# A change to a kernel

A Trainium2 kernel in raw Bass. Each change is traced through the code before it is run; then its result is given, and at the end why.

## The inputs

From the reference program:

~~~python
kernel_name = 'mk_gps_d1_gnn_r8_096f5d'
~~~

The reference program's inputs, by name, type and shape:

~~~text
x: float32 [1250, 512]
src: int32 [40000]
dst: int32 [40000]
L0_gnn_gate_W: float32 [512, 4]
L0_gnn_gate_b: float32 [4]
L0_gnn_Wl: float32 [4, 2, 512, 512]
L0_gnn_bl: float32 [4, 2, 512]
L0_gnn_Wr: float32 [4, 2, 512, 512]
L0_mix_ln1_g: float32 [2, 512]
L0_mix_ln1_b: float32 [2, 512]
L0_mix_ln2_g: float32 [2, 512]
L0_mix_ln2_b: float32 [2, 512]
L0_mix_Wq: float32 [2, 512, 512]
L0_mix_bq: float32 [2, 512]
L0_mix_Wk: float32 [2, 512, 512]
L0_mix_bk: float32 [2, 512]
L0_mix_Wv: float32 [2, 512, 512]
L0_mix_bv: float32 [2, 512]
L0_mix_Wo: float32 [2, 512, 512]
L0_mix_bo: float32 [2, 512]
L0_mix_proj: float32 [2, 256, 64]
L0_mix_W1: float32 [2, 512, 2048]
L0_mix_b1: float32 [2, 2048]
L0_mix_W2: float32 [2, 2048, 512]
L0_mix_b2: float32 [2, 512]
~~~

## The kernel

This version passes the check below. Parts that the changes do not touch are left out, as marked.

~~~python
from contextlib import ExitStack
import numpy as np
import concourse.bass as bass
from concourse import mybir
F32 = mybir.dt.float32
F32R = mybir.dt.float32r
F16 = mybir.dt.float16
BF16 = mybir.dt.bfloat16
I32 = mybir.dt.int32
ACT = mybir.ActivationFunctionType
ALU = mybir.AluOpType
X = mybir.AxisListType.X
MAX_REDUCE = bass.bass_isa.ReduceOp.max
# ... lines 14 to 19 stand in the diff
CE = 125
NC = E // CE
CQ, CR = 4, NC // 4
DG = 50
NG = N // DG
GW = DG * T
ROUND = 1.5 * 2 ** 23
BANKS = 5
SPAN = 2 * P
PIECES = N // SPAN
assert BANKS * DG == SPAN
# ... lines 31 to 38 left out
EXPERTS = 4
DEPTH, HEADS, DH, M = 2, 8, 64, 256
PAIRS = HEADS // 2
VW = DH + 1
# ... lines 43 to 65 left out
def stage_index_and_count(nc, m, x, src, dst, xn_dram):
# ... lines 67 to 69 left out
    with ExitStack() as ctx:
        def sb(name, shape, dt=F32):
            return ctx.enter_context(nc.sbuf_tensor(name, shape, dt))
        def sem(name):
            return ctx.enter_context(nc.semaphore(name))
        def early(name, shape, dt, offset):
            return nc.alloc_sbuf_tensor_at(name, shape, dt, offset=m.at_xnT + offset)
        row_hot = nc.alloc_sbuf_tensor_at("row_hot", [CE, NC, P], BF16, offset=m.at_parts)
        x_in = nc.alloc_sbuf_tensor_at("x_in", [P, T, D], F32, offset=m.at_adjT + 2 * T * SPAN * 4)
# ... lines 79 to 85 left out
        assert 7 * EDGES + GW * 4 <= K * N * 4 and T * D * 4 <= 3 * T * SPAN * 4
# ... lines 87 to 97 left out
        group_hi = sb("group_hi", [CR, NG])
        cand = sb("cand", [CR, 2, CQ, NG])
        ends = sb("ends", [CR, 2, NG])
        ends_all = sb("ends_all", [CR, 2, NG])
        rng = sb("rng", [1, 6, NG])
        shift_i = sb("shift_i", [P, NG], I32)
        off_squared = sb("off_squared", [CE, 2, ROW_BLOCK, P], BF16)
        key_hot = sb("key_hot", [CE, 2, HALF, GW], BF16)
# ... lines 106 to 112 stand in the diff
        ends_local, ends_global, ranges_ready, xn_stored = sem("ends_local"), sem("ends_global"), sem("ranges_ready"), sem("xn_stored")
        keys_ready, rows_ready, hots_ready, slots_free = sem("keys_ready"), sem("rows_ready"), sem("hots_ready"), sem("slots_free")
        group_counted, banks_free, zeroed = sem("group_counted"), sem("banks_free"), sem("zeroed")
        def decode(eng, g):
            entry = eng.value_load(m.ranges[0:1, bass.ds(g, 1)], min_val=0, max_val=(1 << 24) - 1)
            return entry & LO, ((entry >> LO_BITS) & TURNS_LESS) + 1, entry >> (LO_BITS + LOOP_BITS)
        def first_chunk(lo, j):
            return nc.s_assert_within(lo + j * ROUND_CHUNKS, 0, NC - ROUND_CHUNKS, skip_runtime_bounds_check_because="lo + rounds * ROUND_CHUNKS <= NC")
        xv = x.rearrange("(t p) d -> p t d", p=P)
        H = T // 2
        with nc.Block() as block:
            @block.sync
# ... lines 125 to 134 stand in the diff
                pool.memset(m.ident[:], 0.0).then_inc(ident_cleared, 1)
                pool.wait_ge(ident_cleared, 1)
                pool.affine_select(out=m.ident[:], in_=m.ident[:], compare_op=ALU.not_equal, fill=1.0,
                                   base=0, pattern=[[-1, 128]], channel_multiplier=1).then_inc(consts_made, 1)
                pool.memset(m.ones[:], 1.0).then_inc(consts_made, 1)
                pool.memset(m.eps_col[:], LN_EPS).then_inc(consts_made, 1)
                pool.iota(chunk_i[:], pattern=[[CR, CQ]], base=1, channel_multiplier=1).then_inc(consts_made, 1)
                pool.iota(group_i[:], pattern=[[DG, NG]], base=0, channel_multiplier=0).then_inc(consts_made, 1)
                pool.iota(shift_i[:], pattern=[[-GW, NG]], base=0, channel_multiplier=0).then_inc(consts_made, 1)
# ... lines 144 to 153 stand in the diff
                    nc.scalar.activation(m.adjT[:, bass.ds(turn, 1), :, bank * DG:(bank + 1) * DG].rearrange("p o s d -> p (o s) d"),
                                         m.ps[0:P, bank, 0:GW].rearrange("p (d s) -> p s d", s=T),
                                         ACT.Copy).then_inc(banks_free, 1)
                act.sem_inc(banks_free, BANKS)
                act.sem_inc(rows_ready, ROW_BLOCKS_DVE)
                act.wait_ge(consts_made, 7)
                act.wait_ge(edges_copied, 1)
                for bank in range(BANKS):
# ... lines 162 to 186 left out
            def _(vec):
                nc.vector.memset(zeros[:], 0.0).then_inc(zeroed, 1)
                vec.wait_ge(consts_made, 7)
                vec.wait_ge(edges_loaded, 32)
# ... lines 191 to 222 left out
                vec.wait_ge(ends_global, 1)
# ... lines 224 to 263 left out
                        at = first_chunk(lo, j)
                        vec.wait_ge(keys_ready, turn * BANKS + bank + 1)
                        for half in range(2):
                            vec.wait_ge(slots_free, (before + j) * 2 + half + 1)
                            for b in range(HALF):
                                last = nc.vector.tensor_scalar(key_hot[:, half, b, :], m.hot[0:CE, :],
                                                               group_key[:, bank, bass.ds(at + half * HALF + b, 1)], None, ALU.is_equal)
                            last.then_inc(hots_ready, 1)
# ... lines 272 to 279 stand in the diff
                with vec.Fori(1, GROUP_TURNS) as turn:
                    for bank in range(BANKS):
                        key_hots(turn, bank)
            @block.tensor
            def _(pe):
                def count_group(turn, bank):
                    acc = m.ps[0:P, bank, 0:GW]
                    lo, rounds, before = decode(pe, turn * BANKS + bank)
                    pe.wait_ge(banks_free, turn * BANKS + bank + 1)
                    nc.tensor.matmul(acc, zeros[:, 0:P], zeros[:], start=True, stop=False)
                    with pe.Fori(0, rounds) as j:
                        at = first_chunk(lo, j)
                        pe.wait_ge(rows_ready, ((at + ROUND_CHUNKS - 1) >> ROW_BLOCK_BITS) + 1)
                        for half in range(2):
                            pe.wait_ge(hots_ready, (before + j) * 2 + half + 1)
                            for b in range(HALF):
                                last = nc.tensor.matmul(acc, row_hot[:, bass.ds(at + half * HALF + b, 1), :].rearrange("p o n -> p (o n)"),
                                                        key_hot[:, half, b, :], start=False, stop=False)
                            last.then_inc(slots_free, 1)
                    nc.tensor.matmul(acc[:, 0:2], zeros[:, 0:P], zeros[:, 0:2], start=False, stop=True).then_inc(group_counted, 1)
                pe.sem_inc(slots_free, 2)
                pe.wait_ge(consts_made, 7)
# ... lines 302 to 310 left out
                for t in range(T):
# ... lines 312 to 314 left out
                    for k in range(K):
                        last = nc.tensor.transpose(m.ps[:, 5 + t % 3, k * P:(k + 1) * P], m.xn[:, t, k * 128:(k + 1) * 128],
# ... lines 317 to 321 left out
def stage_gates_and_first_sum(nc, m, gate_W, gate_b, adj_dram, Wl, Wr):
    with ExitStack() as ctx:
        def sb(name, shape, dt=F32):
            return ctx.enter_context(nc.sbuf_tensor(name, shape, dt))
        def sem(name):
            return ctx.enter_context(nc.semaphore(name))
        gw = sb("gw", [128, K, EXPERTS])
        gb = sb("gb", [P, EXPERTS])
        lg = sb("lg", [P, T, EXPERTS])
        top = sb("top", [P, T])
        total = sb("total", [P, T])
        gates = sb("gates", [P, EXPERTS, T])
        rank = sb("rank", [P, EXPERTS, T])
        beats = sb("beats", [P, EXPERTS, T])
        deg_part = sb("deg_part", [P, N])
        inv_row = sb("inv_row", [128, N])
# ... lines 338 to 352 left out
        xn_high = sem("xn_high")
        adj_stored = sem("adj_stored")
        GATES_AT = 64
        SUMS = [(f, chunk) for f in range(K) for chunk in CHUNKS]
        RING = 4
        with nc.Block() as block:
            @block.sync
            def _(sp):
# ... lines 361 to 367 stand in the diff
            @block.tensor
            def _(pe):
                pe.wait_ge(gate_loaded, 32)
                for t in range(T):
                    for k in range(K):
                        last = nc.tensor.matmul(m.ps[0:P, 3, GATES_AT + t * EXPERTS:GATES_AT + (t + 1) * EXPERTS], m.xnT[:, k, tile(t)], gw[:, k, :],
                                                start=(k == 0), stop=(k == K - 1))
                last.then_inc(gate_summed, 1)
                n = 0
                for f in range(K):
                    for c0, cn in CHUNKS:
# ... lines 379 to 389 left out
                        for s in range(T):
                            last = nc.tensor.matmul(m.ps[:, 4 + n % RING, 0:cn].rearrange("p (q d) -> p q d", d=SPAN),
                                                    m.xn[:, s, f * 128:(f + 1) * 128], m.adjT[:, c0 // SPAN:(c0 + cn) // SPAN, s, :], start=(s == 0), stop=(s == T - 1))
# ... lines 393 to 413 left out
            def _(vec):
                nc.vector.tensor_reduce(deg_part[:].rearrange("p (q d) -> p q d", d=SPAN), m.adjT[:].rearrange("p q s d -> p q d s"), X, ALU.add)\
# ... lines 416 to 418 left out
                nc.vector.tensor_tensor(lg[:], m.ps[0:P, 3, GATES_AT:GATES_AT + T * EXPERTS].rearrange("p (t e) -> p t e", e=EXPERTS),
                                        gb[:].unsqueeze(1).to_broadcast([P, T, EXPERTS]), ALU.add)
# ... lines 421 to 423 left out
                nc.vector.tensor_tensor(lg[:], lg[:], top[:].unsqueeze(2).to_broadcast([P, T, EXPERTS]), ALU.subtract)\
# ... lines 425 to 444 left out
                def gates_and_ranks():
# ... lines 446 to 450 left out
                    for e in range(EXPERTS):
                        nc.vector.tensor_tensor(gates[:, e, :], lg[:, :, e], total[:], ALU.mult)
                    vec.drain()
                    for e in range(EXPERTS):
                        rest = [f for f in range(EXPERTS) if f != e]
# ... lines 456 to 477 left out
def stage_experts(nc, m, x, Wl, bl, Wr, xn_dram, adj_dram, g_dram, u_dram, gnn_dram):
    G_RING, U_RING = 4, 3
    NC3 = len(CHUNKS)
    HN = K * NC3
    LAST = EXPERTS - 1
    ORDER = (("first", 0), ("first", 1), ("second", 0), ("first", 2), ("second", 1), ("second", 2))
    with ExitStack() as ctx:
        def sb(name, shape, dt=F32):
            return ctx.enter_context(nc.sbuf_tensor(name, shape, dt))
# ... lines 487 to 493 stand in the diff
        BLOCK_BYTES, G_BYTES = K * D * 4, T * D * 4
        at_h = -(-nc.sbuf_base // 64) * 64
        at_g = at_h + 2 * 2 * K * CHUNKS[0][1] * 4
        at_w1 = at_g + 4 * BLOCK_BYTES
        at_land = at_w1 + 4 * BLOCK_BYTES
        assert at_land <= m.at_landing
        at_land = m.at_landing
        at_w1 = at_land - 4 * BLOCK_BYTES
        at_g = at_w1 - 4 * BLOCK_BYTES
        assert at_g + 4 * G_BYTES <= at_land + LAND * BLOCK_BYTES and 2 * G_BYTES >= 4 * BLOCK_BYTES
        def place(name, shape, dt, offset):
            return nc.alloc_sbuf_tensor_at(name, shape, dt, offset=offset)
        hT = place("hT", [128, 2, 2, K, CHUNKS[0][1]], F32R, at_h)
# ... lines 507 to 522 stand in the diff
        assert at_kp + 4 * K * D * 4 >= at_g + 2 * G_BYTES
        assert m.at_xm + T * D * 4 <= at_g
        bl1_loaded, bl1_turned, bl1_ready, bl2_loaded, bl2_used = (
            sem("bl1_loaded"), sem("bl1_turned"), sem("bl1_ready"), sem("bl2_loaded"), sem("bl2_used"))
        landed = m.landed
        w_high, w_split = sem("e_high"), sem("e_split")
        h_summed, h_exact, h_high, h_low = sem("h_summed"), sem("h_exact_ready"), sem("h_high"), sem("h_low")
# ... lines 530 to 535 stand in the diff
        g_high, g_low, out_summed, out_read, out_added = (
            sem("g_high"), sem("g_low"), sem("out_summed"), sem("out_read"), sem("out_added"))
        TILES = [range(*c) for c in GROUPS3]
        with nc.Block() as block:
            @block.sync
            def _(sp):
                def load_block(n):
                    W, layer = (Wl, Wr)[n % 2], n // 2 % 2
                    if n >= LAND:
                        sp.wait_ge(w_split, n - LAND + 1)
                    sp.dma_start(landing[:, n % LAND], W[n // 4, layer].rearrange("(k p) n -> p k n", p=128)).then_inc(landed[n % LAND], 16)
# ... lines 547 to 567 stand in the diff
                load_block(3)
                for e in range(EXPERTS):
                    if e:
                        sp.wait_ge(bl2_used, e)
                    sp.dma_start(bl2[:], bl[e, 1].partition_broadcast(P)).then_inc(bl2_loaded, 16)
                    if e < LAST:
                        load_block(4 * e + 4)
                        load_block(4 * e + 5)
                    store(e, 0)
                    if e == LAST:
                        sp.wait_ge(h_summed, EXPERTS * HN)
                        for n in range(2):
                            sp.wait_ge(g_stored[n], 16 * (T // 2) + 16)
                        for t in range(G_RING):
# ... lines 582 to 586 left out
                    else:
                        load_counts(0)
                        for t in range(G_RING, T):
                            load_g(0, t)
                    store(e, 2)
                for n in range(2):
                    sp.wait_ge(g_stored[n], 16 * (EXPERTS * T // 2) + 16)
                    sp.wait_ge(u_stored[n], 16 * (EXPERTS * T // 2) + 16)
                for e in range(EXPERTS):
                    if e == LAST:
                        sp.wait_ge(out_summed, LAST * T)
                        sp.dma_start(m.mix_landing[:], m.first_mixer_block.rearrange("(k p) n -> p k n", p=128)).then_inc(m.mix_landed, 16)
                    if e == 1:
                        at = 0
                        for c in m.mixer_cols:
# ... lines 602 to 619 stand in the diff
                    c0, cn = CHUNKS[c]
                    for f in range(K):
                        n = c * K + f
                        if n >= 4:
                            pe.wait_ge(h_exact, e * HN + (n - 3))
                        for source, wt in ((MEAN, 0), (XN, 1)):
                            for k in range(K):
                                last = emit_split_product(nc, m.ps[:, n % 4, 0:cn],
# ... lines 628 to 642 left out
                pe.wait_ge(bl1_loaded, EXPERTS * 16)
                nc.tensor.transpose(m.ps[:, 0, 0:EXPERTS * K], bl1_rows[:], m.ident[0:EXPERTS * K, 0:EXPERTS * K]).then_inc(bl1_turned, 1)
                pe.wait_ge(bl1_ready, 1)
                with pe.Fori(0, EXPERTS) as e:
# ... lines 647 to 655 left out
                def counts_times_g(e, half, exact):
                    for t in range(T):
                        pe.wait_ge(adj_loaded[t // 2], 16)
                        pe.wait_ge(out_read, e * T + (t + 1))
                        for s in range(T):
                            counts = adj[:, t // 2, s, tile(t % 2)]
# ... lines 662 to 668 left out
                with pe.Fori(0, EXPERTS // 2) as pair:
# ... lines 670 to 677 left out
            def _(act):
# ... lines 679 to 692 left out
                def stage_g(e, c):
                    for t in TILES[c]:
                        act.wait_ge(g_summed, e * T + (t + 1))
                        act.wait_ge(g_stored[t % 2], e * (16 * T // 2) + 16 * (t // 2 + 1))
                        nc.scalar.activation(staged[:, t % 2, 0], m.ps[0:P, 4 + t % 2 * 2, :], ACT.Copy).then_inc(g_staged, 1)
                def split_g(e, t):
                    n = e * T + t
                    act.wait_ge(g_loaded[n % G_RING], 16 * (n // G_RING + 1))
                    nc.scalar.activation(g[e % 2][:, 0, t, :], g_in[:, n % G_RING], ACT.Copy).then_inc(g_high, 1)
                def expert(e, last):
                    weight_high(2, e)
                    weight_high(3, e)
                    for layer, c in ORDER:
                        if layer == "first":
                            hidden(e, c)
                        else:
                            stage_g(e, c)
                            if last and c == 1:
                                for t in range(T):
                                    split_g(0, t)
                        if (layer, c) == ("first", 2) and not last:
# ... lines 714 to 719 stand in the diff
                weight_high(0, 0)
                weight_high(1, 0)
                with act.Fori(0, LAST) as e:
                    expert(e, False)
                expert(LAST, True)
                for e in range(1, EXPERTS):
                    if e >= 2:
                        act.wait_ge(out_summed, (e - 1) * T)
# ... lines 728 to 730 left out
            def _(pool):
# ... lines 732 to 736 left out
                def expert(e, last):
                    weight_low(2, e)
                    weight_low(3, e)
                    for c, (c0, cn) in enumerate(CHUNKS):
                        for f in range(K):
                            n = c * K + f
                            pool.wait_ge(h_high, e * HN + (n + 1))
                            pool.tensor_tensor(hT[:, c % 2, 1, f, 0:cn], tmp[:, n % 2, 0:cn], hT[:, c % 2, 0, f, 0:cn].bitcast(F32),
                                               ALU.subtract).then_inc(h_low, 1)
# ... lines 746 to 751 stand in the diff
                    expert(e, False)
                expert(LAST, True)
                for e in range(EXPERTS):
                    for t in range(T):
                        n = e * T + t
                        pool.wait_ge(g_high, n + 1)
                        pool.tensor_tensor(g[e % 2][:, 1, t, :], g_in[:, n % G_RING], g[e % 2][:, 0, t, :].bitcast(F32),
                                           ALU.subtract).then_inc(g_low, 1)
            @block.vector
            def _(vec):
                for n in range(2):
                    vec.wait_ge(w_high, n + 1)
# ... lines 764 to 769 stand in the diff
                with vec.Fori(0, EXPERTS) as e:
                    for layer, c in ORDER:
                        c0, cn = CHUNKS[c]
                        if layer == "first":
                            for f in range(K):
                                n = c * K + f
                                vec.wait_ge(h_exact, e * HN + (n + 1))
                                nc.vector.tensor_copy(hT[:, c % 2, 0, f, 0:cn], tmp[:, n % 2, 0:cn]).then_inc(h_high, 1)
                        else:
                            if c == 0:
                                vec.wait_ge(bl2_loaded, e * 16 + 16)
                            for t in TILES[c]:
                                vec.wait_ge(u_summed, e * T + (t + 1))
                                vec.wait_ge(u_stored[t % 2], e * (16 * T // 2) + 16 * (t // 2 + 1))
                                nc.vector.tensor_tensor(staged[:, t % 2, 1], m.ps[0:P, 4 + t % 2 * 2 + 1, :], bl2[:], ALU.add)\
# ... lines 785 to 787 left out
                for e in range(EXPERTS):
                    for t in range(T):
                        n = e * T + t
                        vec.wait_ge(out_summed, n + 1)
                        vec.wait_ge(u_loaded[n % U_RING], 16 * (n // U_RING + 1))
                        nc.vector.scalar_tensor_tensor(o[:, t % 2, :], m.ps[0:P, t % 2, :], m.inv_col[:, t:t + 1], u_in[:, n % U_RING],
                                                       ALU.mult, ALU.add).then_inc(out_read, 1)
                        vec.drain()
# ... lines 796 to 802 stand in the diff
                                vec.wait_ge(m.xm_loaded, 16)
                            nc.vector.bn_stats(m.mixer_stats[:, t, :], m.xm[:, t, :])
def stage_mixer(nc, m, w, gnn_dram):
    WQ, WK, WV, WO = range(4)
    QUARTERS = FF // D
    BLOCKS = 4 + 2 * QUARTERS
    W1 = [4 + 2 * b for b in range(QUARTERS)]
    W2 = [5 + 2 * b for b in range(QUARTERS)]
# ... lines 811 to 813 left out
    xm = m.xm
    with ExitStack() as ctx:
        def sb(name, shape, dt=F32):
            return ctx.enter_context(nc.sbuf_tensor(name, shape, dt))
        def sem(name):
            return ctx.enter_context(nc.semaphore(name))
# ... lines 820 to 846 left out
        SLOT_BYTES, KP_BYTES = 2 * K * D * 4, T * D * 4
        at_y = -(-nc.sbuf_base // 64) * 64
        at_qk = at_y + 2 * K * N * 4
        at_v = m.at_mix
        at_o = at_v + V_BYTES
        at_kp = at_o + KP_BYTES
        assert at_qk + 2 * K * N * 4 <= m.at_xm and at_kp + 2 * KP_BYTES <= nc.sbuf_top
        assert 2 * SLOT_BYTES + K * D * 4 <= 2 * KP_BYTES and 2 * SLOT_BYTES <= V_BYTES + KP_BYTES and SLOT_BYTES <= V_BYTES
# ... lines 855 to 861 stand in the diff
        kp = place("kp", [P, 2, T, D], F32, at_kp)
        landing = m.mix_landing
        v = place("v", [P, T, HEADS, VW], F32, at_v)
        o = place("o", [P, T, D], F32, at_o)
        z = o
        squares = [place(f"squares{n}", [128, N], F32, at_o + n * (T * D * 4 // PAIRS // 32 * 32)) for n in range(PAIRS)]
        assert T * D * 4 // PAIRS // 32 * 32 >= N * 4
        slots = [place(f"wslot{n}", [128, 2, K, D], F32R, (at_kp if n < 2 else at_v) + n % 2 * SLOT_BYTES) for n in range(4)]
# ... lines 870 to 906 left out
        with nc.Block() as block:
            @block.sync
            def _(sp):
                for i in range(DEPTH):
# ... lines 911 to 913 left out
                    for n, a in enumerate(blocks):
# ... lines 915 to 920 left out
                        if n == WQ:
                            pv = w["proj"][i].rearrange("(a p) d -> p a d", p=128)
                            if i:
                                sp.wait_ge(proj_turned, i)
                            for c in range(2):
                                sp.dma_start(proj[:, :, c, :], pv).then_inc(proj_loaded, 16)
                            if i:
                                sp.wait_ge(b2_added, i * T)
                            for j, r in enumerate(("bv", "bo", "b2")):
# ... lines 930 to 936 stand in the diff
                    return slots[SLOT[n]]
                def turn_rows(i, half, g):
                    t0, t1 = GROUPS3[g]
                    pe.wait_ge(z_ready, i * 2 * T + (half * T + t1))
                    for k in range(K):
                        n = g * K + k
                        if n >= 4:
                            pe.wait_ge(exact_ready, i * SPLITS + (turn_split(half, n - 4) + 1))
# ... lines 945 to 1220 left out
            def _(vec):
# ... lines 1222 to 1230 left out
                vec.wait_ge(m.xm_loaded, 16)
                def norm_group(i, half, g):
                    t0, t1 = GROUPS3[g]
                    if half:
                        for t in range(t0, t1):
                            nc.vector.bn_stats(st[:, t, :], xm[:, t, :])
# ... lines 1237 to 1243 left out
                    for t in range(t0, t1):
                        nc.vector.tensor_scalar(z[:, t, :], xm[:, t, :], mv[:, t, 0:1], rstd[:, t:t + 1],
# ... lines 1246 to 1253 left out
                with vec.Fori(0, DEPTH) as i:
# ... lines 1255 to 1281 left out
                    for b in ATTENTION:
                        jk, jf = keys_of(b), features_of(b)
                        for s in range(T + 2):
# ... lines 1285 to 1303 left out
                            if b >= 0 and 0 <= t < T and (t % OUT_TILES == OUT_TILES - 1 or t == T - 1):
# ... lines 1305 to 1307 left out
                                ov = m.ps[0:P, 4 + group % 2, 0:n * 2 * VW].rearrange("p (t h c) -> p t h c", h=2, c=VW)
                                nc.vector.reciprocal(rden[:, group % 2, 0:n, :], ov[:, :, :, DH])
                                vec.drain()
                                nc.vector.tensor_tensor(o[:, t0:t + 1, 2 * b * DH:(2 * b + 2) * DH].rearrange("p t (h c) -> p t h c", h=2),
                                                        ov[:, :, :, 0:DH],
# ... lines 1313 to 1324 left out
                    for g, (t0, t1) in enumerate(GROUPS3):
                        if g == 2:
                            split_group(i, 1, 0)
                        for t in range(t0, t1):
                            vec.wait_ge(wo_summed, i * T + (t + 1))
                            nc.vector.tensor_tensor(xm[:, t, :], xm[:, t, :], m.ps[0:P, 6 + t % 2, :], ALU.add).then_inc(wo_added, 1)
                        vec.drain()
                        norm_group(i, 1, g)
                    def hidden_high(b, c):
                        c0, cn = CHUNKS[c]
                        for f in range(K):
                            n = b * HQ + c * K + f
                            split_high(i, hidden_split(n), hT[:, 0, f, c0:c0 + cn], cn)
                            if n < T:
                                nc.vector.tensor_tensor(xm[:, n, :], xm[:, n, :], rows[:, 2, :], ALU.add).then_inc(b2_added, 1)
# ... lines 1340 to 1342 left out
                    for b in range(QUARTERS):
# ... lines 1344 to 1347 left out
                        for t in range(T):
                            vec.wait_ge(ff_summed, i * FT_ALL + (b * T + t + 1))
                            nc.vector.tensor_tensor(xm[:, t, :], xm[:, t, :], m.ps[0:P, t % 2, :], ALU.add).then_inc(ff_added, 1)
                            if b == QUARTERS - 1:
                                vec.drain()
                                nc.vector.bn_stats(st[:, t, :], xm[:, t, :])
                        vec.drain()
            @block.gpsimd
            def _(pool):
# ... lines 1357 to 1362 left out
                pool.wait_ge(m.xm_loaded, 16)
                for i in range(DEPTH):
# ... lines 1365 to 1369 left out
                    for t in range(T):
                        pool.tensor_tensor(xm[:, t, :], xm[:, t, :], rows[:, 1, :], ALU.add).then_inc(bo_added, 1)
# ... lines 1372 to 1400 left out
def stage_shift_unit(nc, m, out):
    MARK, SHL, SHR, LO, DIGITS, OUT = 0, 39, 40, 64, 16, 128
    WIDE = OUT + 2 * DIGITS
    with ExitStack() as ctx:
        def sb(name, shape, dt=F32):
            return ctx.enter_context(nc.sbuf_tensor(name, shape, dt))
        def sem(name):
            return ctx.enter_context(nc.semaphore(name))
        y = m.xm
        ln = nc.alloc_sbuf_tensor_at("ln", [P, T, D], F32, offset=m.at_xm + T * D * 4)
# ... lines 1411 to 1432 left out
        hot = sb("hot2", [P, T, 2, DIGITS])
        counts_made, var_ready, std_made = sem("counts_made"), sem("var_ready2"), sem("std_made2")
        ln_ready, wide_ready, narrow_ready, out_stored = (
            sem("ln_ready"), sem("wide_ready"), sem("narrow_ready"), sem("out_stored"))
        ov = out.rearrange("(t p) d -> p t d", p=P)
        with nc.Block() as block:
            @block.sync
            def _(sp):
# ... lines 1441 to 1450 stand in the diff
                pool.iota(count_i[:, 1], pattern=[[1, DIGITS]], base=0, channel_multiplier=0).then_inc(counts_made, 1)
                for t in range(T):
                    pool.wait_ge(ln_ready, t + 1)
                    pool.tensor_tensor(ln[:, t, WIDE:], ln[:, t, WIDE:], y[:, t, WIDE:], ALU.add).then_inc(wide_ready, 1)
            @block.scalar
            def _(act):
                act.wait_ge(var_ready, 1)
                nc.scalar.activation(std[:], mv[:, :, 1], ACT.Sqrt, bias=m.eps_col[0:P, :]).then_inc(std_made, 1)
            @block.vector
            def _(vec):
                v = nc.vector
                vec.wait_ge(counts_made, 2)
                v.tensor_copy(down[:], count_i[:, 0])
                v.tensor_copy(up[:], count_i[:, 1])
                vec.wait_ge(m.gnn_loaded, 16)
                for t in range(T):
                    v.tensor_tensor(y[:, t, :], y[:, t, :], m.gnn[:, t, :], ALU.add)
                vec.drain()
                emit_norm_stats(nc, vec, std_made, var_ready, 1, y, st, mv, rstd, std)
                for t in range(T):
                    v.tensor_scalar(ln[:, t, :], y[:, t, :], mv[:, t, 0:1], rstd[:, t:t + 1], ALU.subtract, ALU.mult).then_inc(ln_ready, 1)
                vec.drain()
                v.scalar_tensor_tensor(first[:].rearrange("p t a d -> p t (a d)"), ln[:, :, LO:LO + 3 * DIGITS], 0.5,
                                       ln[:, :, LO:LO + 3 * DIGITS], ALU.is_gt, ALU.bypass)
                for n, c in enumerate((MARK, SHL, SHR)):
                    v.tensor_scalar(flag[:, n, :], ln[:, :, c], 0.5, None, ALU.is_gt)
# ... lines 1477 to 1516 left out
                    v.tensor_tensor(hot[:, :, a, :], up[:].unsqueeze(1).to_broadcast([P, T, DIGITS]),
                                    nibble[:, a, :].unsqueeze(2).to_broadcast([P, T, DIGITS]), ALU.is_equal)
                vec.drain()
                for a in range(2):
                    v.tensor_tensor(hot[:, :, a, :], hot[:, :, a, :], amp[:].unsqueeze(2).to_broadcast([P, T, DIGITS]), ALU.mult)
                vec.drain()
                v.tensor_tensor(ln[:, :, OUT:OUT + 2 * DIGITS], ln[:, :, OUT:OUT + 2 * DIGITS],
                                hot[:].rearrange("p t a d -> p t (a d)"), ALU.add)
# ... lines 1525 to 1535 stand in the diff
            return ctx.enter_context(nc.sbuf_tensor(name, shape, dt))
        m = OnChip()
        m.ps = ctx.enter_context(nc.psum_tensor("ps", [128, 8, 512], F32))
        m.ident = sb("ident", [128, 128])
        m.ones = sb("ones", [128, 128])
        m.eps_col = sb("eps_col", [128, 1])
        m.inv_col = sb("inv_col", [P, T])
        m.gate = sb("gate", [P, EXPERTS, T])
# ... lines 1544 to 1551 left out
        m.gnn_stored = ctx.enter_context(nc.semaphore("gnn_stored"))
        m.gnn_loaded = ctx.enter_context(nc.semaphore("gnn_loaded"))
        m.xm_loaded = ctx.enter_context(nc.semaphore("xm_loaded"))
        m.at_landing = nc.sbuf_top // 32 * 32 - LAND * K * D * 4
        m.landing = nc.alloc_sbuf_tensor_at("landing_blocks", [128, LAND, K, D], F32, offset=m.at_landing)
        with ExitStack() as graph:
            def gsb(name, shape, dt=F32):
                return graph.enter_context(nc.sbuf_tensor(name, shape, dt))
            m.at_parts = -(-nc.sbuf_base // 32) * 32
            m.parts = gsb("parts", [128, 2, 2, K, N], F32R)
            with ExitStack() as counting:
# ... lines 1563 to 1572 stand in the diff
                m.hot = csb("hot", [P, GW], F16)
                m.ranges = csb("ranges", [1, NG], I32)
                stage_index_and_count(nc, m, a["x"], a["src"], a["dst"], xn_dram)
                stage_gates_and_first_sum(nc, m, a["L0_gnn_gate_W"], a["L0_gnn_gate_b"], adj_dram, a["L0_gnn_Wl"], a["L0_gnn_Wr"])
            nc.disable_value_cache = True
            stage_experts(nc, m, a["x"], a["L0_gnn_Wl"], a["L0_gnn_bl"], a["L0_gnn_Wr"], xn_dram, adj_dram, g_dram, u_dram, gnn_dram)
        stage_mixer(nc, m, {k[len("L0_mix_"):]: v for k, v in a.items() if k.startswith("L0_mix_")}, gnn_dram)
        stage_shift_unit(nc, m, out)
# ... lines 1581 to 1583 left out
def kernel(**inputs):
# ... lines 1585 to 1588 left out
    for name in _INS:
        arr = np.ascontiguousarray(inputs[name])
        arrays["in_" + name] = arr
        args[name] = nc.dram_tensor("in_" + name, arr.shape, mybir.dt.from_np(arr.dtype), kind="ExternalInput").ap()
    out = nc.dram_tensor("out", (N, D), F32, kind="ExternalOutput").ap()
# ... lines 1594 to 1596 left out
~~~

## The check

Each version is built for the chip and then run in the instruction-level simulator with its race detector on. The run must end, and the outputs must be finite and agree with the reference within bounds. A version can fail by a data race, a semaphore race, a deadlock, NaN or inf, wrong values, a read of memory that it has not written, or a refusal by the build. The simulator fills memory that was never written with NaN and refuses most reads of bytes that still belong to an earlier tile.

## Change 1, to the kernel above

~~~diff
--- before.py
+++ after.py
@@ -14,6 +14,8 @@
 N, D, E = 1250, 512, 40000
 T = 10
 P = N // T
+ROWS = 128
+EVEN = 112
 K = D // 128
 CHUNKS = ((0, 500), (500, 500), (1000, 250))
 GROUPS3 = ((0, 4), (4, 8), (8, 10))
@@ -106,7 +108,7 @@
         group_key = sb("group_key", [CE, BANKS, NC])
         zeros = sb("zeros", [CE, GW], BF16)
         x_loaded = [sem("x_loaded0"), sem("x_loaded1")]
-        edges_loaded, consts_made, ident_cleared = sem("edges_loaded"), sem("consts_made"), sem("ident_cleared")
+        edges_loaded, consts_made, ident_cleared, pads_made = sem("edges_loaded"), sem("consts_made"), sem("ident_cleared"), sem("pads_made")
         var_ready, std_made, xn_ready, xn_turned, xnT_copied = (
             sem("var_ready"), sem("std_made"), sem("xn_ready"), sem("xn_turned"), sem("xnT_copied"))
         edge_cols_ready, edges_turned, edges_copied = sem("edge_cols_ready"), sem("edges_turned"), sem("edges_copied")
@@ -125,10 +127,12 @@
             def _(sp):
                 for n, a in enumerate((src, dst)):
                     sp.dma_start(edge_i[:, n], a.rearrange("(q r e) -> r q e", q=CQ, e=CE)).then_inc(edges_loaded, 16)
+                sp.wait_ge(pads_made, 1)
                 for h in range(2):
-                    sp.dma_start(x_in[:, h * H:(h + 1) * H, :], xv[:, h * H:(h + 1) * H, :]).then_inc(x_loaded[h], 16)
+                    for p0, p1 in ((0, EVEN), (EVEN, P)):
+                        sp.dma_start(x_in[p0:p1, h * H:(h + 1) * H, :], xv[p0:p1, h * H:(h + 1) * H, :]).then_inc(x_loaded[h], 16)
                 sp.wait_ge(xn_ready, T)
-                sp.dma_start(xn_dram.rearrange("(t p) d -> p t d", p=P), m.xn[:]).then_inc(xn_stored, 16)
+                sp.dma_start(xn_dram, m.xn_rows[:]).then_inc(xn_stored, 16)
                 sp.wait_ge(xn_stored, 16)
             @block.gpsimd
             def _(pool):
@@ -144,10 +148,15 @@
                 pool.iota(hot_i[:], pattern=[[1, GW]], base=0, channel_multiplier=0).then_inc(consts_made, 1)
                 pool.wait_ge(ends_local, 1)
                 pool.partition_all_reduce(ends_all[:], ends[:], CR, MAX_REDUCE).then_inc(ends_global, 1)
+                pool.wait_ge(ends_global, 1)
+                pool.memset(m.adjT_rows[96:ROWS], 0.0).then_inc(pads_made, 1)
+                pool.wait_ge(pads_made, 1)
+                pool.memset(m.xn_rows[96:ROWS], 0.0).then_inc(pads_made, 1)
             @block.scalar
             def _(act):
                 def group_keys(g, bank):
                     nc.scalar.activation(group_key[:, bank, :], m.keyT[:], ACT.Identity, bias=m.shift[0:CE, bass.ds(g, 1)]).then_inc(keys_ready, 1)
+                act.wait_ge(pads_made, 1)
                 def keep_counts(turn, bank):
                     act.wait_ge(group_counted, turn * BANKS + bank + 1)
                     act.wait_ge(group_counted, 1)
@@ -272,8 +281,9 @@
                 for bank in range(BANKS):
                     key_hots(0, bank)
                 for h in range(2):
-                    vec.wait_ge(x_loaded[h], 16)
+                    vec.wait_ge(x_loaded[h], 32)
                 emit_norm_stats(nc, vec, std_made, var_ready, 1, x_in, st, mv, rstd, std)
+                vec.wait_ge(pads_made, 2)
                 for t in range(T):
                     nc.vector.tensor_scalar(m.xn[:, t, :], x_in[:, t, :], mv[:, t, 0:1], rstd[:, t:t + 1],
                                             ALU.subtract, ALU.mult).then_inc(xn_ready, 1)
@@ -361,7 +371,7 @@
                 sp.dma_start(gw[:], gate_W.rearrange("(k p) e -> p k e", p=128)).then_inc(gate_loaded, 16)
                 sp.dma_start(gb[:], gate_b.partition_broadcast(P)).then_inc(gate_loaded, 16)
                 for n in range(PIECES):
-                    sp.dma_start(adj_dram[n], m.adjT[:, n]).then_inc(adj_stored, 16)
+                    sp.dma_start(adj_dram[n], m.adjT_rows[:, n]).then_inc(adj_stored, 16)
                 for n, W in enumerate((Wl, Wr)):
                     sp.dma_start(m.landing[:, n], W[0, 0].rearrange("(k p) n -> p k n", p=128)).then_inc(m.landed[n], 16)
                 sp.wait_ge(adj_stored, 16 * PIECES)
@@ -487,7 +497,8 @@
         def sem(name):
             return ctx.enter_context(nc.semaphore(name))
         tmp = sb("h_exact", [128, 2, CHUNKS[0][1]])
-        staged = sb("staged", [P, 2, 2, D])
+        staged_rows = sb("staged", [ROWS, 2, 2, D])
+        staged = staged_rows[0:P]
         bl1_rows = sb("bl1_rows", [EXPERTS * K, 128])
         bl1 = sb("bl1", [128, EXPERTS * K])
         bl2 = sb("bl2", [P, D])
@@ -507,16 +518,21 @@
         w2 = place("w2", [128, 2, 2, K, D], F32R, at_g)
         w1 = place("w1", [128, 2, 2, K, D], F32R, at_w1)
         landing = m.landing
-        adj = place("adj", [P, PIECES, T, SPAN], F32R, m.at_parts)
+        adj_rows = place("adj", [ROWS, PIECES, T, SPAN], F32R, m.at_parts)
+        adj = adj_rows[0:P]
         at_acc = m.at_parts + -(-T * N * 4 // 64) * 64
-        acc = place("acc", [P, T, D], F32, at_acc)
-        g_in = place("g_in", [P, G_RING, D], F32, at_acc + G_BYTES)
+        acc_rows = place("acc", [ROWS, T, D], F32, at_acc)
+        acc = acc_rows[0:P]
+        g_rows = place("g_in", [ROWS, G_RING, D], F32, at_acc + G_BYTES)
+        g_in = g_rows[0:P]
         assert at_acc + G_BYTES + G_RING * D * 4 <= m.at_parts + 4 * K * N * 4
         g = [place(f"g{n}", [P, 2, T, D], F32R, at_g + (1 - n) * 2 * G_BYTES) for n in range(2)]
-        u_in = place("u_in", [P, U_RING, D], F32, at_h)
+        u_rows = place("u_in", [ROWS, U_RING, D], F32, at_h)
+        u_in = u_rows[0:P]
         o = place("o_gnn", [P, 2, D], F32, at_h + U_RING * D * 4)
         m.at_xm = at_h + (U_RING + 2) * D * 4
-        m.xm = place("xm", [P, T, D], F32, m.at_xm)
+        xm_rows = place("xm", [ROWS, T, D], F32, m.at_xm)
+        m.xm = xm_rows[0:P]
         m.at_mix = m.at_xm + T * D * 4
         at_kp = m.at_mix + V_BYTES + T * D * 4
         m.mix_landing = place("mix_landing", [128, K, D], F32, at_kp + 4 * K * D * 4)
@@ -530,6 +546,7 @@
         g_summed, g_staged, u_summed, u_staged = sem("g_summed"), sem("g_staged"), sem("u_summed"), sem("u_staged")
         g_stored = [sem("g_stored0"), sem("g_stored1")]
         u_stored = [sem("u_stored0"), sem("u_stored1")]
+        staged_cleared = sem("staged_cleared")
         adj_loaded, x_loaded = [sem(f"adj_loaded{n}") for n in range(PIECES)], [sem(f"x_loaded{n}") for n in range(PIECES)]
         g_loaded = [sem(f"g_loaded{n}") for n in range(G_RING)]
         u_loaded = [sem(f"u_loaded{n}") for n in range(U_RING)]
@@ -547,21 +564,21 @@
                 def store(e, c):
                     for t in TILES[c]:
                         sp.wait_ge(g_staged, e * T + t + 1 + 2)
-                        sp.dma_start(g_dram[e, t], staged[:, t % 2, 0]).then_inc(g_stored[t % 2], 16)
+                        sp.dma_start(g_dram[e, t], staged_rows[:, t % 2, 0]).then_inc(g_stored[t % 2], 16)
                         sp.wait_ge(u_staged, e * T + t + 1 + 2)
-                        sp.dma_start(u_dram[e, t], staged[:, t % 2, 1]).then_inc(u_stored[t % 2], 16)
+                        sp.dma_start(u_dram[e, t], staged_rows[:, t % 2, 1]).then_inc(u_stored[t % 2], 16)
                 def load_counts(n):
-                    sp.dma_start(adj[:, n].bitcast(F32), adj_dram[n]).then_inc(adj_loaded[n], 16)
+                    sp.dma_start(adj_rows[:, n].bitcast(F32), adj_dram[n]).then_inc(adj_loaded[n], 16)
                 def load_g(e, t):
                     n = e * T + t
                     if n >= G_RING:
                         sp.wait_ge(g_low, n - G_RING + 1)
-                    sp.dma_start(g_in[:, n % G_RING], g_dram[e, t]).then_inc(g_loaded[n % G_RING], 16)
+                    sp.dma_start(g_rows[:, n % G_RING], g_dram[e, t]).then_inc(g_loaded[n % G_RING], 16)
                 def load_u(e, t):
                     n = e * T + t
                     if n >= U_RING:
                         sp.wait_ge(out_added, n - U_RING + 1)
-                    sp.dma_start(u_in[:, n % U_RING], u_dram[e, t]).then_inc(u_loaded[n % U_RING], 16)
+                    sp.dma_start(u_rows[:, n % U_RING], u_dram[e, t]).then_inc(u_loaded[n % U_RING], 16)
                 for e in range(EXPERTS):
                     sp.dma_start(bl1_rows[e * K:(e + 1) * K, :], bl[e, 0].rearrange("(k p) -> k p", p=128)).then_inc(bl1_loaded, 16)
                 load_block(2)
@@ -602,18 +619,19 @@
                             n = DEPTH * c.shape[1] // 128
                             sp.dma_start(m.col_rows[at:at + n, :], c.rearrange("l (k p) -> (l k) p", p=128)).then_inc(m.cols_loaded, 16)
                             at += n
-                        sp.dma_start(m.xm[:], xn_dram.rearrange("(t p) d -> p t d", p=P)).then_inc(m.xm_loaded, 16)
+                        sp.dma_start(xm_rows[:], xn_dram).then_inc(m.xm_loaded, 16)
                     for t in range(T):
                         load_u(e, t)
                         if e == 0 and t % 2 == 0:
                             n = t // 2
-                            sp.dma_start(acc[:, t:t + 2, :], x[t * P:(t + 2) * P, :].rearrange("(t p) d -> p t d", p=P)).then_inc(x_loaded[n], 16)
+                            for p0, p1 in ((0, EVEN), (EVEN, P)):
+                                sp.dma_start(acc[p0:p1, t:t + 2, :], x[t * P:(t + 2) * P, :].rearrange("(t p) d -> p t d", p=P)[p0:p1]).then_inc(x_loaded[n], 16)
                             if n + 1 < PIECES:
                                 load_counts(n + 1)
                         if e < LAST:
                             load_g(e + 1, t)
                 sp.wait_ge(out_added, EXPERTS * T)
-                sp.dma_start(gnn_dram.rearrange("(t p) d -> p t d", p=P), acc[:]).then_inc(m.gnn_stored, 16)
+                sp.dma_start(gnn_dram, acc_rows[:]).then_inc(m.gnn_stored, 16)
             @block.tensor
             def _(pe):
                 def first_layer(e, c):
@@ -714,6 +732,7 @@
                             weight_high(4, e)
                             weight_high(5, e)
                     act.wait_ge(u_summed, e * T + T)
+                act.wait_ge(staged_cleared, 1)
                 act.sem_inc(g_staged, 2)
                 act.sem_inc(g_stored[0], 16)
                 act.sem_inc(g_stored[1], 16)
@@ -746,6 +765,7 @@
                     if not last:
                         weight_low(4, e)
                         weight_low(5, e)
+                pool.memset(staged_rows[96:ROWS], 0.0).then_inc(staged_cleared, 1)
                 pool.sem_inc(h_low, 2)
                 pool.wait_ge(w_split, 2)
                 with pool.Fori(0, LAST) as e:
@@ -764,6 +784,7 @@
                     nc.vector.tensor_tensor(w1[:, n, 1], landing[:, n], w1[:, n, 0].bitcast(F32), ALU.subtract).then_inc(w_split, 1)
                 vec.wait_ge(bl1_turned, 1)
                 nc.vector.tensor_copy(bl1[:], m.ps[:, 0, 0:EXPERTS * K]).then_inc(bl1_ready, 1)
+                vec.wait_ge(staged_cleared, 1)
                 vec.sem_inc(u_staged, 2)
                 vec.sem_inc(u_stored[0], 16)
                 vec.sem_inc(u_stored[1], 16)
@@ -796,7 +817,7 @@
                         nc.vector.tensor_scalar(o[:, t % 2, :], o[:, t % 2, :], 0.0, m.gate[:, e, t:t + 1], ALU.max, ALU.mult)
                         vec.drain()
                         if e == 0:
-                            vec.wait_ge(x_loaded[t // 2], 16)
+                            vec.wait_ge(x_loaded[t // 2], 32)
                         nc.vector.tensor_tensor(acc[:, t, :], acc[:, t, :], o[:, t % 2, :], ALU.add).then_inc(out_added, 1)
                         if e == LAST - 1:
                             if t == 0:
@@ -855,7 +876,8 @@
         def place(name, shape, dt, offset):
             return nc.alloc_sbuf_tensor_at(name, shape, dt, offset=offset)
         yT = place("yT", [128, 2, K, N], F32R, at_y)
-        m.gnn = place("gnn", [P, T, D], F32, at_y)
+        gnn_rows = place("gnn", [ROWS, T, D], F32, at_y)
+        m.gnn = gnn_rows[0:P]
         qT = place("qT", [128, K, N], F32, at_qk)
         kT = place("kT", [128, K, N], F32, at_qk + K * N * 4)
         hT = place("hidT", [128, 2, K, N], F32R, at_qk)
@@ -930,7 +952,7 @@
                                 sp.dma_start(rows[:, j], w[r][i].partition_broadcast(P)).then_inc(rows_loaded, 16)
                 sp.wait_ge(h_summed, DEPTH * QUARTERS * HQ)
                 sp.wait_ge(m.gnn_stored, 16)
-                sp.dma_start(m.gnn[:], gnn_dram.rearrange("(t p) d -> p t d", p=P)).then_inc(m.gnn_loaded, 16)
+                sp.dma_start(gnn_rows[:], gnn_dram).then_inc(m.gnn_loaded, 16)
             @block.tensor
             def _(pe):
                 def parts(n):
@@ -1441,10 +1463,12 @@
                 for h in range(2):
                     a, b = h * T // 2, (h + 1) * T // 2
                     sp.wait_ge(wide_ready, b)
-                    sp.dma_start(ov[:, a:b, WIDE:], ln[:, a:b, WIDE:]).then_inc(out_stored, 16)
+                    for p0, p1 in ((0, EVEN), (EVEN, P)):
+                        sp.dma_start(ov[p0:p1, a:b, WIDE:], ln[p0:p1, a:b, WIDE:]).then_inc(out_stored, 16)
                 sp.wait_ge(narrow_ready, 1)
-                sp.dma_start(ov[:, :, 0:WIDE], ln[:, :, 0:WIDE]).then_inc(out_stored, 16)
-                sp.wait_ge(out_stored, 48)
+                for p0, p1 in ((0, EVEN), (EVEN, P)):
+                    sp.dma_start(ov[p0:p1, :, 0:WIDE], ln[p0:p1, :, 0:WIDE]).then_inc(out_stored, 16)
+                sp.wait_ge(out_stored, 96)
             @block.gpsimd
             def _(pool):
                 pool.iota(count_i[:, 0], pattern=[[-1, DIGITS]], base=DIGITS, channel_multiplier=0).then_inc(counts_made, 1)
@@ -1525,11 +1549,11 @@
                 vec.drain()
                 v.tensor_tensor(ln[:, :, 0:WIDE], ln[:, :, 0:WIDE], y[:, :, 0:WIDE], ALU.add).then_inc(narrow_ready, 1)
 def gps_block(nc, a, out):
-    xn_dram = nc.dram_tensor("xn_dram", [N, D], F32, kind="Internal").ap()
-    adj_dram = nc.dram_tensor("adj_dram", [PIECES, P, T, SPAN], F32, kind="Internal").ap()
-    g_dram = nc.dram_tensor("g_dram", [EXPERTS, T, P, D], F32, kind="Internal").ap()
-    u_dram = nc.dram_tensor("u_dram", [EXPERTS, T, P, D], F32, kind="Internal").ap()
-    gnn_dram = nc.dram_tensor("gnn_dram", [N, D], F32, kind="Internal").ap()
+    xn_dram = nc.dram_tensor("xn_dram", [ROWS, T, D], F32, kind="Internal").ap()
+    adj_dram = nc.dram_tensor("adj_dram", [PIECES, ROWS, T, SPAN], F32, kind="Internal").ap()
+    g_dram = nc.dram_tensor("g_dram", [EXPERTS, T, ROWS, D], F32, kind="Internal").ap()
+    u_dram = nc.dram_tensor("u_dram", [EXPERTS, T, ROWS, D], F32, kind="Internal").ap()
+    gnn_dram = nc.dram_tensor("gnn_dram", [ROWS, T, D], F32, kind="Internal").ap()
     with ExitStack() as ctx:
         ctx.enter_context(nc.allow_non_contiguous_dma(reason="bias vectors, one feature per partition"))
         def sb(name, shape, dt=F32):
@@ -1563,10 +1587,12 @@
                 def csb(name, shape, dt=F32):
                     return counting.enter_context(nc.sbuf_tensor(name, shape, dt))
                 m.at_adjT = -(-nc.sbuf_base // 32) * 32
-                m.adjT = csb("adjT", [P, PIECES, T, SPAN])
+                m.adjT_rows = csb("adjT", [ROWS, PIECES, T, SPAN])
+                m.adjT = m.adjT_rows[0:P]
                 m.at_xnT = -(-nc.sbuf_base // 32) * 32
                 m.xnT = csb("xnT", [128, K, N])
-                m.xn = csb("xn", [P, T, D])
+                m.xn_rows = csb("xn", [ROWS, T, D])
+                m.xn = m.xn_rows[0:P]
                 m.src_rowT = csb("src_rowT", [CE, NC])
                 m.keyT = csb("keyT", [CE, NC])
                 m.shift = csb("shift", [P, NG])
~~~

### Trace

1. Hunks in order.
   - New constants ROWS=128 and EVEN=112, and semaphore `pads_made`.
   - Block 1 SP: waits `pads_made` 1. `x_in` is loaded as 0:112 and 112:125 for each half. `xn_rows` (128 rows) goes to a reshaped `xn_dram`.
   - Block 1 Pool: waits `ends_global`, then clears rows 96:128 of `adjT_rows` and `xn_rows`. ACT waits `pads_made` 1; Vector waits 32 per `x_loaded` and `pads_made` 2.
   - Gates: 128-row stores of `adjT_rows`.
   - Experts: 128-row `staged`, `adj`, `acc`, `g_in`, `u_in`, `xm`; semaphore `staged_cleared`; x loads in two DMAs; the Vector wait becomes 32.
   - Mixer: `gnn_rows`. Last stage: six output DMAs with a wait of 96. The DRAM shapes change.
   - `adjT` and `xn` become views 0:P.

2. Sizes: P=125, SPAN=250, PIECES=1250//250=5. `adjT` has 5·10·250·4 = 50000 bytes per partition, and `xn` 20480. Going from 125 to 128 rows adds no bytes per partition, since allocation reserves all partitions. Every `at_...` offset stays as it was.

3. Does the `adjT` clear hit live bytes? `x_in` starts at `at_adjT + 20000` and ends at 40480, inside `adjT`, so rows 96:124 are shared. SP runs `sp.wait_ge(pads_made, 1)` before both `x_in` loads, which puts the clear first. ACT, the writer of counts through `keep_counts`, waits for the same value at its start. Rows 125:127 then get no other printed write and stay zero. The `early` tensors start at `at_xnT`, and the printed assert bounds `7 * EDGES + GW * 4` by K*N*4 = 20000, the size of `xnT`, so they lie outside `adjT` and `xn`. Lines 79 to 85 are left out, so their individual offsets cannot be listed.

4. Can the ACT wait at its block start close a cycle? Pool needs `ends_local`, then its own `ends_global`, then clears.
   - Pool makes all 7 `consts_made` before `pool.wait_ge(ends_local, 1)`: affine_select, ones, eps, chunk, group, shift, hot.
   - ACT itself waits for `edges_copied`, so ACT is evidently not what makes that copy.
   - `ends` comes before Vector's `vec.wait_ge(ends_global, 1)`. ACT's printed products are `keys_ready`, `banks_free` and the `rows_ready` seed. Their printed consumers are `key_hots` and `count_group`, both fed by `m.ranges`, which follows the global ends.
   - Lines 191 to 222 and 162 to 186 are left out, so a hidden Vector wait on ACT before `ends_local` is not visible. The printed lines show no cycle.

5. `pads_made` values: the first clear gives 1. Pool waits for that before issuing the second, which gives 2. Waits for 1 (SP, ACT, Pool) can be met only by way of the first increment. Vector's wait for 2 needs both. The Trainium skill's GPSIMD page warns that consecutive Pool instructions are no barrier between cores; here Pool waits on the completion semaphore, and the two memsets touch disjoint bytes. Rows 96:124 of `xn` are overwritten only after Vector's wait for 2, so the zeros cannot land over results.

6. `x_loaded[h]` in block 1: two DMAs of 16 make 32, and the wait is 32. That is the full sum, so partial engine completions of either DMA cannot satisfy it. Row ranges 0:112 and 112:125 cover 125 without overlap.

7. The `xn_dram` store reads `xn_rows[:]`: rows 0:124 after `xn_ready` ≥ T, rows 125:127 after the clear, through Vector's wait for `pads_made` 2 before its first `xn_ready` increment. Source and destination are both [128,10,512]. The later load `xm_rows[:], xn_dram` uses the same shape, so `xm[p,t,:]` still receives token t·125+p. No other use of `xn_dram` is printed.

8. `adj_dram[n]` is [128,10,250] and `adjT_rows[:, n]` is the same shape, with rows 125:127 zero. The reload into `adj_rows[:, n].bitcast(F32)` matches. Matmuls use `adj`, 125 rows, so the pad never enters a product.

9. `staged`: who writes rows 125:127 before `store` reads 128 rows? `pool.memset(staged_rows[96:ROWS], 0.0).then_inc(staged_cleared, 1)` comes first in Pool's printed main body, ahead of its `w_split` wait. ACT waits for it before seeding `g_staged` with 2, and Vector before seeding `u_staged` with 2. SP's first store needs `g_staged` ≥ 0+0+1+2 = 3: the seed plus ACT's write for tile 0. For e=3, t=9 it needs 43, which is 2+40+1.

10. That last count needs resolving: e·T+t+1+2 with e=3, t=9 is 30+9+3 = 42, and 2 plus 40 writes is 42. The 43 in step 9 was a slip. Rows 96:124 written by ACT or Vector come after the clear on every path, so no write race arises.

11. `g_rows` and `u_rows` reload [128,512] tiles from stores of 128 rows, all of them written. Do the extra rows collide with old users? `u_rows` and `xm_rows` lie over `hT`, a 128-partition tensor; rows 125:127 are live for exactly as long as rows 0:124, and SP's waits for the last `g_stored` and `u_stored` precede the loads. Rows 125:127 under `adj_rows` and `g_rows`, over `parts`, are likewise live as long as the others, and `sp.wait_ge(h_summed, EXPERTS * HN)` precedes those loads.

12. `acc_rows[:]` is stored to `gnn_dram`, yet x fills only 0:125 and Vector adds only to 125 rows. Are rows 125:127 unwritten? `at_acc` is `at_parts` + 50048 (50000 rounded to 64), and the span ends at 70528. `parts` is [128,2,2,K,N], 80000 bytes per partition on 128 partitions. That range is elements 12512 to 17632, in the high and low parts of the second index. `first_layer` consumes these as split operands over all CHUNKS and k, contracting 128 rows, so they must have been written on all 128 partitions. `adj_rows` ends at 50000, below `acc`, and `g_rows` starts at 70528, above it.

13. Do those leftovers count as another tile's bytes? The tensors are raw overlays at explicit offsets, with no pool slot handed over; the physical bytes are written and finite. The writers finished before the `h_summed` values that SP awaited, so no race is left. The Trainium skill does not say how a checker labels overlays. The values reach `gnn_rows` rows 125:127, while only `m.gnn` 0:125 is added into y, so the junk stays out of the output.

14. `gnn_rows` covers 20480 bytes of `yT` (40000), also 128 partitions. The `h_summed` and `gnn_stored` waits stand before the load, and `m.gnn` is read after `gnn_loaded` 16.

15. Experts' `x_loaded[n]`: for t=0,2,4,6,8, n=0..4, each semaphore gets 2·16=32, and Vector waits 32 on `t // 2`. The slice `[p0:p1]` follows the rearrange to p t d, giving matching [112,2,512] and [13,2,512].

16. Output: two halves by two pieces plus two narrow pieces is six DMAs, 96 in all, equal to the wait. The regions are disjoint and cover 125 rows. Every added memset starts at partition 96, spans 32 partitions and writes SBUF from Pool, which is legal. Views such as `m.adjT[:, bass.ds(turn, 1), ...]` index access patterns, the same operations as on handles.

17. No fault was found. The riskiest new access is the read of `acc_rows` rows 125:127, closed by `m.parts = gsb("parts", [128, 2, 2, K, N], F32R)` having been filled on 128 partitions. Next is ACT's early wait, with left-out lines between. The forecast is a pass, with residual risk on those two.

Verdict before the run: it passes the check (chance of passing: 80 in 100).

### Result

The version read memory that it had not written, or went out of bounds.

~~~text
RuntimeError: Attempt to read data for sbuf tensor acc_3599 (id: 76) accessed memory that's potentially conflicting with
  - parts (line 1583, 
~~~

## Trying a fix

The message names a read of `acc_3599` (id 76) that may conflict with `parts`. Its line 1583 is the allocating `return` in `gsb`, shifted by 24 from 1559; the text is cut there. The change stores `acc_rows[:]`, 128 rows, to `gnn_dram`, but the x loads and Vector write only rows 0:124. Rows 125:127 still hold bytes of `parts`; step 13 wrongly let them pass. One repair is to write those rows as `acc`, after the last matmul on `parts` and before x lands on rows 96:124. Pool can clear 96:128 after `h_summed` reaches EXPERTS*HN, the count SP already uses before overwriting `parts`. Clearing at the block start would destroy live operands. The other printed 128-row stores have cleared pads, and the reloads fill all 128 rows.

~~~diff
--- before.py
+++ after.py
@@ -547,5 +547,5 @@
         g_stored = [sem("g_stored0"), sem("g_stored1")]
         u_stored = [sem("u_stored0"), sem("u_stored1")]
-        staged_cleared = sem("staged_cleared")
+        staged_cleared, acc_cleared = sem("staged_cleared"), sem("acc_cleared")
         adj_loaded, x_loaded = [sem(f"adj_loaded{n}") for n in range(PIECES)], [sem(f"x_loaded{n}") for n in range(PIECES)]
         g_loaded = [sem(f"g_loaded{n}") for n in range(G_RING)]
@@ -610,4 +610,5 @@
                     sp.wait_ge(g_stored[n], 16 * (EXPERTS * T // 2) + 16)
                     sp.wait_ge(u_stored[n], 16 * (EXPERTS * T // 2) + 16)
+                sp.wait_ge(acc_cleared, 1)
                 for e in range(EXPERTS):
                     if e == LAST:
@@ -772,4 +773,6 @@
                     expert(e, False)
                 expert(LAST, True)
+                pool.wait_ge(h_summed, EXPERTS * HN)
+                pool.memset(acc_rows[96:ROWS], 0.0).then_inc(acc_cleared, 1)
                 for e in range(EXPERTS):
                     for t in range(T):
~~~

Rows 125:127 now get zeros written through `acc_rows`, and SP waits for them before any x load, so the store reads only written rows. Pool's new wait follows its last hidden split, whose sums PE has already made, and needs nothing SP sends later, so no cycle appears. One semaphore and no SBUF bytes are added. The remaining risk is a second fault in the mixer or the last stage that the first one hid. Chance of passing: 87 in 100.

The patched version failed with a data race.

~~~text
RaceCondition: Serialization hazard (Pool instruction with Q7 core 6 writing SBUF partitions 96-111 then Pool instruction with Q7 core 0 writing SBUF partitions 96-111): the earlier instruction is Pool instruction #97 and engine Pool is only synchronized with Pool instructions through #95 when the current instruction issues; two Q7 cores both reading, or both writing, the same 16 SBUF partitions at the same time can corrupt data and hang the Pool engine (seen on trn2 hardware). Make the Pool engine wait for the earlier instruction's completion before it issues the current one.
Earlier instruction:
I-6592 :  PL TensorTensor wait:S[h_high]>=48 out=[dt.float32r@hT_3595_set+3500:[[8000, 128], [1, 250]]] in=[dt.float32@h_exact_set+500:[[1000, 128], [1, 250]], dt.float32@hT_3595_set+1500:[[8000, 128], [1, 250]]] op=AluOpType.subtract  update:S[h_low]++1
Current instruction:
[cut]
~~~

### A second try, on top of the first

The run no longer reports the read of `acc`; the first patch fell short on Pool's own order. The last `TensorTensor` on `hT`, instruction #97, starts at partition 0, so core 6 writes 96-111. The cut current instruction is likely the new memset, whose start at 96 gives core 0 those rows. `h_summed` at EXPERTS*HN only vouches for Pool through #95, since the sums run ahead of the splits. Pool seeds `h_low` with 2 and adds HN=12 per expert, so 50, EXPERTS*HN+2, proves all splits complete. The same slip waits behind the memset: the g subtraction again starts at partition 0, and `g_high` does not depend on `acc_cleared`, so Pool must also wait for its own clear. The earlier `staged_rows` clear was not flagged; ACT's wait for `staged_cleared` precedes its weight splits.

~~~diff
--- before.py
+++ after.py
@@ -774,5 +774,7 @@
                 expert(LAST, True)
                 pool.wait_ge(h_summed, EXPERTS * HN)
+                pool.wait_ge(h_low, EXPERTS * HN + 2)
                 pool.memset(acc_rows[96:ROWS], 0.0).then_inc(acc_cleared, 1)
+                pool.wait_ge(acc_cleared, 1)
                 for e in range(EXPERTS):
                     for t in range(T):
~~~

Both sides of the memset are now closed by completion counts from Pool's own instructions. Neither can block: the 48 splits and the seed of 2 are already issued before the first wait, and the memset before the second. No semaphore or memory is added. What remains is the chance that the store of `acc_rows`, or something in the mixer or last stage, fails where the simulator has not reached before. Chance of passing: 87 in 100.

The patched version passed the check.

The run confirms the two patches together; the patched version was not run on a chip. They cure both faults: rows 125:127 of `acc` are written, and Pool's clear is ordered on both sides. The 128-row store stays. No run tested either new Pool wait alone, and `pool.wait_ge(h_summed, EXPERTS * HN)` is likely implied by `h_low` at 50. Clearing `g_high` of any dependence on `acc_cleared` partly guesses at left-out lines 582 to 586. The message gives #95 as the bound but does not say which wait supplies it, so the second try's words that `h_summed` vouches for Pool through #95 are unsupported. Pool's own wait in #97 for `h_high` at 48 is the likelier source, by way of the two-slot ring of `tmp`; ACT's waits in that chain are left out.

## Why change 1 failed

The rule comes from the stated check: most reads of bytes that still belong to an earlier tile are refused. Before the change, `acc` was `[P, T, D]`, so `acc[:]` stored just the 125 rows that its loads and adds had written.

The first try brought the second fault. In a Pool compute instruction the Q7 cores are counted from the operand's start partition, so starts at 0 and at 96 give the same 16 rows to different cores. Where both read, or both write, those rows, Pool needs a wait for the earlier instruction's completion or an explicit drain before it issues the later one.

By the code, only the checker objects to the first fault. The three rows would pass through DRAM to `gnn_rows` 125:127, and only `m.gnn`, rows 0:125, is added into `y`. The failing version was not run on a chip. The second fault is a real hazard on trn2.

The trace in hindsight. Steps 12 and 13 went wrong. Step 12 found the place exactly: "yet x fills only 0:125 and Vector adds only to 125 rows. Are rows 125:127 unwritten?" It then counted earlier writes to `parts` as cover. Step 13 dismissed the ownership rule with "The tensors are raw overlays at explicit offsets, with no pool slot handed over". The check's own text already decided it.

The code also pointed there. Of the widened buffers, `staged_rows`, `adjT_rows` and `xn_rows` each get a Pool memset of `[96:ROWS]`, while `g_rows`, `u_rows`, `adj_rows`, `xm_rows` and `gnn_rows` are filled by 128-row loads. `acc_rows` alone gets neither before being read at full height. Step 17 ranked this read riskiest and closed it with the `parts` allocation, which is the other tensor's name. Its "No fault was found" rests on that and is false.

Step 9's 43 was rightly corrected to 42 in step 10.

The first try added a memset that starts at partition 96 right behind Pool work that starts at 0. Its wait for `h_summed` ordered the clear after PE's reads, but not after Pool's own last splits.

To carry over. When an overlaid SBUF tensor is padded to more partitions and then stored whole, find for the added rows a write under that tensor's own name before the store; old writes under the previous tensor's name do not satisfy this checker. If Pool makes that write from another start partition, order it by completion against the Pool instructions before and after it in which a different core would write the same 16 partitions, unless an existing wait already does so.
